# Attention phase: SP-queue start-up sequence, ordering of the first two context-transpose loads

A Trainium2 kernel in raw Bass, reviewed for correctness before it was run.

## The reference

~~~python
import numpy as np
import jax
import jax.numpy as jnp
def _softmax(x, axis=-1):
    return jax.nn.softmax(x, axis=axis)
def _gelu(x):
    return jax.nn.gelu(x, approximate=True)
def _silu(x):
    return jax.nn.silu(x)
def _sigmoid(x):
    return jax.nn.sigmoid(x)
def _layernorm(x, axis=-1, eps=1e-05):
    m = jnp.mean(x, axis=axis, keepdims=True)
    v = jnp.var(x, axis=axis, keepdims=True)
    return (x - m) / jnp.sqrt(v + eps)
def _scatter_add(tgt, idx, src, axis=0):
    return tgt.at[idx].add(src)
def _segment_sum(src, seg, n):
    return jax.ops.segment_sum(src, seg, n)
kernel_name = 'mk_perceiver_d1_seqx_r4_bc1ea7'
def setup_inputs(seed: int=0):
    np.random.seed(seed)
    _w = jnp.asarray
    def _rec_inputs():
        import jax
        import jax.numpy as jnp
        _rk = jax.random.key(seed)
        x = 7.22e-05 + 1 * jax.random.normal(jax.random.fold_in(_rk, 1), (32, 64, 256), jnp.float32)
        _lenS = 64 - jax.random.randint(jax.random.fold_in(_rk, 7), (32,), 0, max(1, 64 // 4) + 1, jnp.int32)
        _lenS2 = 1601 - jax.random.randint(jax.random.fold_in(_rk, 8), (32,), 0, max(1, 1601 // 4) + 1, jnp.int32)
        _ctx_768P = jax.random.normal(jax.random.fold_in(_rk, 11), (32, 16, 192), jnp.float32)
        _ctx_768c = jax.random.dirichlet(jax.random.fold_in(_rk, 511), 0.3 * jnp.ones((16,), jnp.float32), (32, 1601))
        _ctx_768t = jnp.einsum('bsk,bkd->bsd', _ctx_768c, _ctx_768P)
        _ctx_768t = _ctx_768t * jax.lax.rsqrt(jnp.mean(jnp.square(_ctx_768t)) + 1e-12) * 0.953939
        ctx_768 = -7.36909e-05 + 0.999899 * (_ctx_768t + 0.3 * jax.random.normal(jax.random.fold_in(_rk, 611), (32, 1601, 192), jnp.float32))
        return (x, ctx_768)
    x, ctx_768 = _rec_inputs()
    def _L0_xattn_setup():
        import jax, jax.numpy as jnp
        import numpy as np
        NUM_HEADS = 16
        HEAD_DIM = 64
        INNER = NUM_HEADS * HEAD_DIM
        QUERY_DIM = 256
        CONTEXT_DIM = 192
        SCALE = HEAD_DIM ** (-0.5)
        key = jax.random.key(seed)
        ks = jax.random.split(key, 6)
        B, NQ, NKV = (8, 256, 512)
        query = jax.random.normal(ks[0], (B, NQ, QUERY_DIM), dtype=jnp.float32)
        context = jax.random.normal(ks[1], (B, NKV, CONTEXT_DIM), dtype=jnp.float32)
        w_q = jax.random.normal(ks[2], (QUERY_DIM, INNER), dtype=jnp.float32) * QUERY_DIM ** (-0.5)
        w_kv = jax.random.normal(ks[3], (CONTEXT_DIM, 2 * INNER), dtype=jnp.float32) * CONTEXT_DIM ** (-0.5)
        w_out = jax.random.normal(ks[4], (INNER, QUERY_DIM), dtype=jnp.float32) * INNER ** (-0.5)
        b_out = jax.random.normal(ks[5], (QUERY_DIM,), dtype=jnp.float32) * 0.01
        return {'query': query, 'context': context, 'w_q': w_q, 'w_kv': w_kv, 'w_out': w_out, 'b_out': b_out}
    _L0_xattn_all = _L0_xattn_setup()
    _L0_xattn_in = {k: v for k, v in _L0_xattn_all.items() if k in ('w_q', 'w_kv', 'w_out', 'b_out')}
    del _L0_xattn_all
    def _L0_attn_setup():
        import jax, jax.numpy as jnp
        import numpy as np
        H = 256
        B = 8
        T = 512
        key = jax.random.key(seed)
        ks = jax.random.split(key, 12)
        s = 1.0 / np.sqrt(H)
        return {'x': jax.random.normal(ks[0], (B, T, H), dtype=jnp.float32), 'time_decay': jax.random.normal(ks[1], (H,), dtype=jnp.float32) * 0.1, 'time_first': jax.random.normal(ks[2], (H,), dtype=jnp.float32) * 0.1, 'time_mix_key': jax.random.uniform(ks[3], (1, 1, H), dtype=jnp.float32), 'time_mix_value': jax.random.uniform(ks[4], (1, 1, H), dtype=jnp.float32), 'time_mix_receptance': jax.random.uniform(ks[5], (1, 1, H), dtype=jnp.float32), 'Wk': jax.random.normal(ks[6], (H, H), dtype=jnp.float32) * s, 'Wv': jax.random.normal(ks[7], (H, H), dtype=jnp.float32) * s, 'Wr': jax.random.normal(ks[8], (H, H), dtype=jnp.float32) * s, 'Wo': jax.random.normal(ks[9], (H, H), dtype=jnp.float32) * s, 'bo': jax.random.normal(ks[10], (H,), dtype=jnp.float32) * 0.01}
    _L0_attn_all = _L0_attn_setup()
    _L0_attn_in = {k: v for k, v in _L0_attn_all.items() if k in ('time_decay', 'time_first', 'time_mix_key', 'time_mix_value', 'time_mix_receptance', 'Wk', 'Wv', 'Wr', 'Wo', 'bo')}
    del _L0_attn_all
    def _L0_ffn_setup():
        import jax, jax.numpy as jnp
        import numpy as np
        B, S, D = (4, 512, 256)
        N_EXPERTS, EXPERT_SIZE = (16, 64)
        WIDTH = N_EXPERTS * EXPERT_SIZE
        key = jax.random.key(seed)
        k_x, k_w1, k_w2, k_g = jax.random.split(key, 4)
        x = jax.random.normal(k_x, (B, S, D), dtype=jnp.float32)
        w1 = jax.random.normal(k_w1, (D, WIDTH), dtype=jnp.float32) / np.sqrt(D).astype(np.float32)
        b1 = jnp.zeros((WIDTH,), dtype=jnp.float32)
        w2 = jax.random.normal(k_w2, (WIDTH, D), dtype=jnp.float32) / np.sqrt(WIDTH).astype(np.float32)
        b2 = jnp.zeros((D,), dtype=jnp.float32)
        return {'x': x, 'w1': w1, 'b1': b1, 'w2': w2, 'b2': b2}
    _L0_ffn_all = _L0_ffn_setup()
    _L0_ffn_in = {k: v for k, v in _L0_ffn_all.items() if k in ('w1', 'b1', 'w2', 'b2')}
    del _L0_ffn_all
    return {'x': x, 'ctx_768': ctx_768, 'L0_xattn_w_q': _L0_xattn_in['w_q'], 'L0_xattn_w_kv': _L0_xattn_in['w_kv'], 'L0_xattn_w_out': _L0_xattn_in['w_out'], 'L0_xattn_b_out': _L0_xattn_in['b_out'], 'L0_attn_time_decay': _L0_attn_in['time_decay'], 'L0_attn_time_first': _L0_attn_in['time_first'], 'L0_attn_time_mix_key': _L0_attn_in['time_mix_key'], 'L0_attn_time_mix_value': _L0_attn_in['time_mix_value'], 'L0_attn_time_mix_receptance': _L0_attn_in['time_mix_receptance'], 'L0_attn_Wk': _L0_attn_in['Wk'], 'L0_attn_Wv': _L0_attn_in['Wv'], 'L0_attn_Wr': _L0_attn_in['Wr'], 'L0_attn_Wo': _L0_attn_in['Wo'], 'L0_attn_bo': _L0_attn_in['bo'], 'L0_ffn_w1': _L0_ffn_in['w1'], 'L0_ffn_b1': _L0_ffn_in['b1'], 'L0_ffn_w2': _L0_ffn_in['w2'], 'L0_ffn_b2': _L0_ffn_in['b2']}
def reference(x, ctx_768, L0_xattn_w_q, L0_xattn_w_kv, L0_xattn_w_out, L0_xattn_b_out, L0_attn_time_decay, L0_attn_time_first, L0_attn_time_mix_key, L0_attn_time_mix_value, L0_attn_time_mix_receptance, L0_attn_Wk, L0_attn_Wv, L0_attn_Wr, L0_attn_Wo, L0_attn_bo, L0_ffn_w1, L0_ffn_b1, L0_ffn_w2, L0_ffn_b2):
    import jax
    import jax.numpy as jnp
    def _L0_xattn_ref(query, context, w_q, w_kv, w_out, b_out):
        import jax, jax.numpy as jnp
        import numpy as np
        NUM_HEADS = 16
        HEAD_DIM = 64
        INNER = NUM_HEADS * HEAD_DIM
        QUERY_DIM = 256
        CONTEXT_DIM = 192
        SCALE = HEAD_DIM ** (-0.5)
        B, NQ, _ = query.shape
        NKV = context.shape[1]
        q = query @ w_q
        kv = context @ w_kv
        k, v = jnp.split(kv, 2, axis=-1)
        q = q.reshape(B, NQ, NUM_HEADS, HEAD_DIM).transpose(0, 2, 1, 3)
        k = k.reshape(B, NKV, NUM_HEADS, HEAD_DIM).transpose(0, 2, 1, 3)
        v = v.reshape(B, NKV, NUM_HEADS, HEAD_DIM).transpose(0, 2, 1, 3)
        scores = jnp.einsum('bhqd,bhkd->bhqk', q, k) * SCALE
        attn = jax.nn.softmax(scores, axis=-1)
        out = jnp.einsum('bhqk,bhkd->bhqd', attn, v)
        out = out.transpose(0, 2, 1, 3).reshape(B, NQ, INNER)
        return out @ w_out + b_out
    def _L0_attn_ref(x, time_decay, time_first, time_mix_key, time_mix_value, time_mix_receptance, Wk, Wv, Wr, Wo, bo):
        import jax, jax.numpy as jnp
        import numpy as np
        H = 256
        B = 8
        T = 512
        shifted = jnp.pad(x, ((0, 0), (1, 0), (0, 0)))[:, :-1]
        k_in = x * time_mix_key + shifted * (1.0 - time_mix_key)
        v_in = x * time_mix_value + shifted * (1.0 - time_mix_value)
        r_in = x * time_mix_receptance + shifted * (1.0 - time_mix_receptance)
        k = jnp.einsum('bth,oh->bto', k_in, Wk)
        v = jnp.einsum('bth,oh->bto', v_in, Wv)
        r = jax.nn.sigmoid(jnp.einsum('bth,oh->bto', r_in, Wr))
        td = jnp.exp(-jnp.exp(time_decay))
        def step(carry, kv):
            num, den = carry
            k_t, v_t = kv
            e = jnp.exp(time_first + k_t)
            out_t = (num + e * v_t) / (den + e)
            ek = jnp.exp(k_t)
            return ((td * num + ek * v_t, td * den + ek), out_t)
        init = (jnp.zeros((x.shape[0], x.shape[2]), x.dtype), jnp.zeros((x.shape[0], x.shape[2]), x.dtype))
        _, wkv = jax.lax.scan(step, init, (k.transpose(1, 0, 2), v.transpose(1, 0, 2)))
        wkv = wkv.transpose(1, 0, 2)
        return jnp.einsum('bth,oh->bto', r * wkv, Wo) + bo
    def _L0_ffn_ref(x, w1, b1, w2, b2):
        import jax, jax.numpy as jnp
        import numpy as np
        B, S, D = (4, 512, 256)
        N_EXPERTS, EXPERT_SIZE = (16, 64)
        WIDTH = N_EXPERTS * EXPERT_SIZE
        h = jax.nn.relu(jnp.einsum('bsd,dw->bsw', x, w1) + b1)
        return jnp.einsum('bsw,wd->bsd', h, w2) + b2
    x = x + _L0_xattn_ref(_layernorm(x, axis=-1), ctx_768, L0_xattn_w_q, L0_xattn_w_kv, L0_xattn_w_out, L0_xattn_b_out)
    x = x + _L0_attn_ref(_layernorm(x, axis=-1), L0_attn_time_decay, L0_attn_time_first, L0_attn_time_mix_key, L0_attn_time_mix_value, L0_attn_time_mix_receptance, L0_attn_Wk, L0_attn_Wv, L0_attn_Wr, L0_attn_Wo, L0_attn_bo)
    x = x + _L0_ffn_ref(_layernorm(x, axis=-1), L0_ffn_w1, L0_ffn_b1, L0_ffn_w2, L0_ffn_b2)
    return x
_drawn_inputs = setup_inputs
def setup_inputs(seed=0):
    import zlib
    import numpy as np
    out = dict(_drawn_inputs(seed))
    spreads = {'L0_ffn_b1': (0.0, 0.1), 'L0_ffn_b2': (0.0, 0.1)}
    factors = {'L0_xattn_b_out': 5.668,
     'L0_attn_time_decay': 5.774,
     'L0_attn_time_first': 7.222,
     'L0_attn_bo': 6.587}
    for name, (base, spread) in spreads.items():
        noise = np.random.default_rng([zlib.crc32(name.encode()), seed]).standard_normal(out[name].shape)
        drawn = base * np.exp(spread * noise) if base else spread * noise
        out[name] = jnp.asarray(drawn.astype(out[name].dtype))
    for name, factor in factors.items():
        out[name] = (out[name] * factor).astype(out[name].dtype)
    return out
~~~

## The kernel before

This version failed with a semaphore race:

~~~text
SemaphoreRace: SP (I-1289) increments semaphore 125:p2_ct_a_in from 16 to 32 and is not ordered after Activation (I-2548)'s wait for it >= 16, which can be met by SP (I-1278) (incremented it to 16) and also by this update: on hardware the wait may pass after either.
~~~

Parts that the change does not touch are left out, as marked.

~~~python
import numpy as np
import concourse.bass as bass
from concourse import mybir
from contextlib import ExitStack
F32 = mybir.dt.float32
F32R = mybir.dt.float32r
ALU = mybir.AluOpType
ACT = mybir.ActivationFunctionType
AX = mybir.AxisListType
P = 128
NB, NQ, DM = 32, 64, 256
NKV, DC = 1601, 192
NH, DH = 16, 64
INNER = NH * DH
HQ = NH * NQ
TOK = NB * NQ
TT = TOK // P
DCB = DC - P
SCALE = DH ** -0.5
EPS = 1e-5
def bits(ap):
    return ap.bitcast(F32)
# ... lines 23 to 27 left out
def project_queries(nc, x, w_q, wkT, qk_dram):
    KB = DM // P
    NC, CT = 4, TOK // 4
    CB = CT // NQ
    HP = NH // 2
    NSTG = 4
    PPB = HP // NSTG
    with ExitStack() as ctx:
        sb = lambda name, shape, dt=F32: ctx.enter_context(nc.sbuf_tensor("p1_" + name, shape, dt))
        pb = lambda name, shape: ctx.enter_context(nc.psum_tensor("p1_" + name, shape, F32))
        sem = lambda name: ctx.enter_context(nc.semaphore("p1_" + name))
# ... lines 39 to 63 left out
        NT = NC * KB
        AHEAD = KB
# ... lines 66 to 178 left out
                per = CT // P
                if n >= 2:
                    pe.wait_ge(tp_lo, n - 1)
                pe.wait_ge(xn_done, (c + 1) * per)
                for i in range(per):
                    last = nc.tensor.transpose(tp[n % 2][:, i * P:(i + 1) * P],
                                               xt[:, c * per + i, k * P:(k + 1) * P], ident[:, :])
                last.then_inc(tp_ready, 1)
            def q_pair(c, j, first):
                if first and j == 0:
                    pe.wait_ge(wq_lo_done, 1)
                    pe.wait_ge(tp_lo, AHEAD)
                if not first and isinstance(c, int) and c == 1 and j == 0:
                    pe.wait_ge(tp_lo, NT)
                if not first or j >= 2:
                    pe.wait_ge(stack_lo, c * HP + (j - 1))
                terms = [(wh, xh, k) for k in range(KB) for wh, xh in ((wq_hi, xT_hi), (wq_lo, xT_hi), (wq_hi, xT_lo))]
                for n, (w, xv, k) in enumerate(terms):
                    last = nc.tensor.matmul(qp[j % 2][:, :], w[:, k, j * P:(j + 1) * P], xv[:, k, bass.ds(c * CT, CT)],
                                            start=n == 0, stop=n == len(terms) - 1)
                last.then_inc(q_ready, 1)
            def qk_pair(c, j, first):
                pe.wait_ge(stack_lo, c * HP + (j + 1))
                if first and j == 0:
                    pe.wait_ge(wk_lo_done, 1)
                for r in range(2):
                    s = stack[:, j % 2, r, :]
                    if not first or j >= 1:
                        pe.wait_ge(evac_act, c * NH + (2 * (j - 1) + r + 1))
                        pe.wait_ge(evac_dve, c * NH + (2 * (j - 1) + r + 1))
                    h = 2 * j + r
                    for n, w in enumerate((wks_hi, wks_lo)):
                        nc.tensor.matmul(ap[r][:, :], w[:, h, 0:P], s, start=n == 0, stop=n == 1)
                    for n, w in enumerate((wks_hi, wks_lo)):
                        last = nc.tensor.matmul(bp[r][:, :], w[:, h, P:DC], s, start=n == 0, stop=n == 1)
                    last.then_inc(qk_ready, 1)
            def chunk(c, first, last):
                for j in range(HP):
                    if first and j + AHEAD < NT:
                        transposes(j + AHEAD)
                    if j + 1 < HP:
                        q_pair(c, j + 1, first)
                    elif not last:
                        q_pair(c + 1, 0, False)
                    qk_pair(c, j, first)
            for n in range(AHEAD):
                transposes(n)
            q_pair(0, 0, True)
            chunk(0, True, False)
            with pe.Fori(1, NC - 1) as c:
                chunk(c, False, False)
            chunk(NC - 1, False, True)
def newton_rstd(nc, dve, std, std_done):
    nc.vector.reciprocal(std[:, 2, :], std[:, 1, :]).then_inc(std_done, 1)
    dve.wait_ge(std_done, 2)
    nc.vector.tensor_tensor(std[:, 2, :], std[:, 2, :], std[:, 0, :], ALU.mult).then_inc(std_done, 1)
    dve.wait_ge(std_done, 3)
    nc.vector.tensor_tensor(std[:, 1, :], std[:, 1, :], std[:, 2, :], ALU.add).then_inc(std_done, 1)
    dve.wait_ge(std_done, 4)
    nc.vector.reciprocal(std[:, 2, :], std[:, 1, :]).then_inc(std_done, 1)
    dve.wait_ge(std_done, 5)
    nc.vector.tensor_scalar(std[:, 3, :], std[:, 2, :], 2.0, None, ALU.mult).then_inc(std_done, 1)
    dve.wait_ge(std_done, 6)
def attend(nc, ctx_in, ctxT_in, qk_dram, o_dram):
    G, R = 4, 32
    KT = -(-NKV // P)
    GK = KT * R
    PW = G * GK
    LG = (NKV - (G - 1) * GK) // R
    SB = HQ // P
    STEPS = SB * NB
    SPB = 2
    SPP = SPB * SB
    PPB = SB // 2
    LAG = 4
    OB = DC // R
    CW = NKV + NKV % 2
    CHALF = [(0, 802), (802, CW)]
    EDGE = (CW - 2 * 512) // 4 * 2
    CHUNKS = [(0, EDGE), (EDGE, EDGE + 512), (EDGE + 512, EDGE + 1024), (EDGE + 1024, CW)]
    S0 = 512 - EDGE
    MID = EDGE + 512
    THALF = [(0, 7), (7, KT)]
    MOVES = 16 * G * G
    with ExitStack() as ctx:
        sb = lambda name, shape, dt=F32: ctx.enter_context(nc.sbuf_tensor("p2_" + name, shape, dt))
        pb = lambda name, shape: ctx.enter_context(nc.psum_tensor("p2_" + name, shape, F32))
        sem = lambda name: ctx.enter_context(nc.semaphore("p2_" + name))
        raw = sb("raw", [P, KT, DC])
        stage = sb("stage", [P, 2 * HQ])
        nat = [sb(f"nat{i}", [P, KT, 2 * DC], F32R) for i in range(2)]
        ct_hi = [sb(f"ct_hi{i}", [P, 2, CW], F32R) for i in range(2)]
        ct_lo = [sb(f"ct_lo{i}", [P, CW], F32R) for i in range(2)]
        q_hi = [sb(f"q_hi{i}", [P, 2, HQ], F32R) for i in range(2)]
        q_lo = [sb(f"q_lo{i}", [P, 2, HQ], F32R) for i in range(2)]
        prob = sb("prob", [P, PW])
        turned = sb("turned", [P, 4, PW])
        landed = sb("landed", [P, 4, G, KT, R])
        pt_hi, pt_lo = sb("pt_hi", [P, KT, G, R], F32R), sb("pt_lo", [P, KT, G, R], F32R)
        part, o_q = sb("part", [P, DC]), sb("o_q", [P, DC])
        o_t = sb("o_t", [P, OB, SB, R])
        halfmax, negmax = sb("halfmax", [P, 2, 2]), sb("negmax", [P, 2])
        rowsum, rowtot, rinv = sb("rowsum", [P, 2, 2]), sb("rowtot", [P, 2]), sb("rinv", [P, SB])
        scores = pb("scores", [P, 2048])
        acc = [pb(f"acc{i}", [P, 512]) for i in range(2)]
        raw_in, ct_a_in, ct_b_in, qk_in = sem("raw_in"), sem("ct_a_in"), sem("ct_b_in"), sem("qk_in")
        padded = sem("padded")
        ct_a_hi_done, ct_a_done = sem("ct_a_hi_done"), sem("ct_a_done")
        ct_b_hi_done, ct_b_done = sem("ct_b_hi_done"), sem("ct_b_done")
        q_hi_done, q_done = sem("q_hi_done"), sem("q_done")
        nat_hi_done, nat_done = sem("nat_hi_done"), sem("nat_done")
        left_ready, scores_ready = sem("left_ready"), sem("scores_ready")
        halfmax_done, max_done = sem("halfmax_done"), sem("max_done")
        exp_left, exp_done = sem("exp_left"), sem("exp_done")
        rowtot_done, rinv_done = sem("rowtot_done"), sem("rinv_done")
        turned_done = sem("turned_done")
        moved = [sem("moved0"), sem("moved1")]
        pt_hi_done, pt_lo_done = sem("pt_hi_done"), sem("pt_lo_done")
        acc_ready, part_done, acc_read, o_done = sem("acc_ready"), sem("part_done"), sem("acc_read"), sem("o_done")
        stored = [sem("stored0"), sem("stored1")]
        block = ctx.enter_context(nc.Block())
        first_a = turned[:, 0, 0:CW]
        first_q = turned[:, 1:3, :].rearrange("p s n -> p (s n)")[:, 0:2 * HQ].rearrange("p (k n) -> p k n", n=HQ)
        first_b = turned[:, 3, 0:CW]
        stage_q = stage[:, :].rearrange("p (k n) -> p k n", n=HQ)
        by_step = lambda t: t.rearrange("p (i s x) -> p s i x", s=SB, x=R)
        stepped = lambda t: t.rearrange("p (s i x) -> p s i x", i=G, x=R)
        by_tile = lambda slot, t0, t1: landed[:, slot, :, t0:t1, :].rearrange("p i t x -> p t i x")
        def passes(eng, body):
            body(0, True, False)
            with eng.Fori(1, NB // SPB - 1) as r:
                body(r, False, False)
            body(NB // SPB - 1, False, True)
        @block.sync
        def _(sp):
            def load_raw(n):
                src = ctx_in[bass.ds(n, 1), :, :].rearrange("a k c -> (a k) c")
                for g in range(G):
                    tiles = KT if g < G - 1 else LG
                    rows = src[g * GK:g * GK + tiles * R, :].rearrange("(t x) c -> x t c", x=R)
                    sp.dma_start(raw[g * R:(g + 1) * R, 0:tiles, :], rows).then_inc(raw_in, 16)
                tail = (G - 1) * GK + LG * R
                sp.dma_start(raw[(G - 1) * R:(G - 1) * R + NKV - tail, LG, :], src[tail:NKV, :]).then_inc(raw_in, 16)
            def load_ct_a(n, dst=stage):
                src = ctxT_in[bass.ds(n, 1), :, :].rearrange("a c k -> (a c) k")
                sp.dma_start(dst[:, 0:NKV], src[0:P, :]).then_inc(ct_a_in, 16)
            def load_ct_b(n, dst=stage):
                src = ctxT_in[bass.ds(n, 1), :, :].rearrange("a c k -> (a c) k")
                sp.dma_start(dst[0:DCB, 0:NKV], src[P:DC, :]).then_inc(ct_b_in, 16)
                sp.dma_start(dst[DCB:P, 0:NKV], src[P:DC, :]).then_inc(ct_b_in, 16)
            def load_qk(n, dst=stage_q):
                src = qk_dram[bass.ds(n, 1), :, :].rearrange("a c n -> (a c) n")
                sp.dma_start(dst[:, 0, :], src[0:P, :]).then_inc(qk_in, 16)
                sp.dma_start(dst[0:DCB, 1, :], src[P:DC, :]).then_inc(qk_in, 16)
                sp.dma_start(dst[DCB:P, 1, :], src[P:DC, :]).then_inc(qk_in, 16)
            def move(m, par, fresh):
                sp.wait_ge(turned_done, m * 2 + 2)
                if not fresh:
                    sp.wait_ge(pt_lo_done, m * 4 - 4)
                slots = slice(2 * par, 2 * par + 2)
                for i in range(G):
                    for g in range(G):
                        dst = landed[g * R:(g + 1) * R, slots, i, :, :].rearrange("p s t x -> p s (t x)")
                        sp.dma_start(dst, turned[i * R:(i + 1) * R, slots, g * GK:(g + 1) * GK]).then_inc(moved[par], 16)
            def store(b, half):
                sp.wait_ge(o_done, b * SB + (half + 1) * (SB // 2))
                w = SB // 2
                dst = o_dram[bass.ds(b, 1), :, :].rearrange("a (k x) (i n) -> i x (a k) n", x=R, i=G)
                for i in range(G):
                    src = o_t[i * R:(i + 1) * R, :, half * w:(half + 1) * w, :].rearrange("p k s x -> p k (s x)")
                    sp.dma_start(dst[i, :, :, half * w * R:(half + 1) * w * R], src).then_inc(stored[half], 16)
            def body(r, first, last):
                for u in range(SPB):
                    n = r * SPB + u
                    begins, ends = first and u == 0, last and u == SPB - 1
                    if not begins and not ends:
                        sp.wait_ge(ct_b_done, n * 2 + 2)
                        load_ct_a(n + 1)
                    if not begins:
                        move(n * PPB - 1, 1, False)
                        store(n - 1, 0)
                    if not ends:
                        sp.wait_ge(ct_a_done, n * 2 + 4)
                        load_qk(n + 1)
                    move(n * PPB, 0, begins)
                    if not ends:
                        sp.wait_ge(nat_done, n * 2 + 2)
                        load_raw(n + 1)
                    move(n * PPB + 1, 1, begins)
                    if not begins:
                        store(n - 1, 1)
                    if not ends:
                        sp.wait_ge(q_done, n * 2 + 4)
                        load_ct_b(n + 1)
                    move(n * PPB + 2, 0, False)
            sp.wait_ge(padded, 5)
            load_ct_a(0, first_a)
            load_qk(0, first_q)
            load_ct_b(0, first_b)
            load_raw(0)
            load_ct_a(1)
            passes(sp, body)
            move(NB * PPB - 1, 1, False)
            store(NB - 1, 0)
            store(NB - 1, 1)
            for s in stored:
                sp.wait_ge(s, 16 * G * NB)
        @block.gpsimd
        def _(pool):
            nc.gpsimd.memset(first_a[:, NKV:CW], 0.0).then_inc(padded, 1)
            nc.gpsimd.memset(first_b[:, NKV:CW], 0.0).then_inc(padded, 1)
            nc.gpsimd.memset(stage[:, NKV:CW], 0.0).then_inc(padded, 1)
            nc.gpsimd.memset(prob[:, NKV:PW], 0.0).then_inc(padded, 1)
            pool.wait_ge(padded, 4)
            nc.gpsimd.memset(raw[(G - 1) * R:P, :, :], 0.0).then_inc(padded, 1)
            pool.wait_ge(padded, 5)
            def low(p, slot):
                for h, (t0, t1) in enumerate(THALF):
                    pool.wait_ge(pt_hi_done, p * 2 + (h + 1))
                    nc.gpsimd.tensor_tensor(pt_lo[:, t0:t1, :, :], by_tile(slot, t0, t1), bits(pt_hi[:, t0:t1, :, :]),
                                            ALU.subtract).then_inc(pt_lo_done, 1)
            def prepare(n, u, par, ends):
                if u in (0, 1) and not ends:
                    lo, hi = CHALF[u]
                    pool.wait_ge(ct_a_hi_done, n * 2 + (3 + u))
                    nc.gpsimd.tensor_tensor(ct_lo[1 - par][:, lo:hi], stage[:, lo:hi], bits(ct_hi[1 - par][:, 0, lo:hi]),
                                            ALU.subtract).then_inc(ct_a_done, 1)
                if u in (3, 4) and not ends:
                    pool.wait_ge(q_hi_done, n * 2 + u)
                    nc.gpsimd.tensor_tensor(stepped(q_lo[1 - par][:, u - 3, :]), by_step(stage_q[:, u - 3, :]),
                                            bits(stepped(q_hi[1 - par][:, u - 3, :])), ALU.subtract).then_inc(q_done, 1)
                if u in (6, 7) and not ends:
                    lo, hi = CHALF[u - 6]
                    pool.wait_ge(ct_b_hi_done, n * 2 + (u - 3))
                    dst = ct_hi[1 - par][DCB:P, 1, lo:hi]
                    nc.gpsimd.tensor_tensor(dst, stage[DCB:P, lo:hi], bits(dst), ALU.subtract).then_inc(ct_b_done, 1)
            def prepare_nat(n, h, par):
                t0, t1 = THALF[h]
                x = nat[par]
                pool.wait_ge(nat_hi_done, n * 2 + (h + 1))
                nc.gpsimd.tensor_tensor(x[:, t0:t1, DC:2 * DC], raw[:, t0:t1, :], bits(x[:, t0:t1, 0:DC]),
                                        ALU.subtract).then_inc(nat_done, 1)
            def body(r, first, last):
                for j in range(SPP):
                    u, n, par = j % SB, r * SPB + j // SB, j // SB
                    begins, ends = first and j < SB, last and j >= SB
                    if not (first and j < LAG):
                        low(r * SPP + (j - LAG), j % 4)
                    prepare(n, u, par, ends)
                    if u == 2 and not begins:
                        prepare_nat(n, 1, par)
                    if u == 5 and not ends:
                        prepare_nat(n + 1, 0, 1 - par)
            passes(pool, body)
            for j in range(LAG):
                low(STEPS + j - LAG, j % 4)
        @block.scalar
        def _(act):
            def half_out(p, ring, par, fresh):
                act.wait_ge(acc_ready, p + 1)
                act.wait_ge(rinv_done, p + 1)
                if not fresh:
                    act.wait_ge(acc_read, p)
                nc.scalar.activation(part[:, :], acc[par][:, DC:2 * DC], ACT.Copy, scale=rinv[:, ring:ring + 1]).then_inc(part_done, 1)
            def high(p, count, slot, fresh):
                act.wait_ge(moved[slot // 2], count)
                if not fresh:
                    act.wait_ge(acc_ready, p)
                for t0, t1 in THALF:
                    nc.scalar.activation(pt_hi[:, t0:t1, :, :], by_tile(slot, t0, t1), ACT.Copy).then_inc(pt_hi_done, 1)
            def prepare(n, u, par, ends):
                if u in (0, 1) and not ends:
                    lo, hi = CHALF[u]
                    act.wait_ge(ct_a_in, n * 16 + 32)
                    nc.scalar.activation(ct_hi[1 - par][:, 0, lo:hi], stage[:, lo:hi], ACT.Copy).then_inc(ct_a_hi_done, 1)
                if u in (3, 4) and not ends:
                    act.wait_ge(qk_in, n * 48 + 96)
                    nc.scalar.activation(stepped(q_hi[1 - par][:, u - 3, :]), by_step(stage_q[:, u - 3, :]), ACT.Copy).then_inc(q_hi_done, 1)
                if u in (6, 7) and not ends:
                    lo, hi = CHALF[u - 6]
                    act.wait_ge(ct_b_in, n * 32 + 64)
                    nc.scalar.activation(ct_hi[1 - par][:, 1, lo:hi], stage[:, lo:hi], ACT.Copy).then_inc(ct_b_hi_done, 1)
            def prepare_nat(n, h, par, fresh):
                t0, t1 = THALF[h]
                act.wait_ge(raw_in, n * 80 + 80)
                if not fresh:
                    act.wait_ge(acc_ready, n * SB - SB)
                nc.scalar.activation(nat[par][:, t0:t1, 0:DC], raw[:, t0:t1, :], ACT.Copy).then_inc(nat_hi_done, 1)
            def step(r, j, first):
                s, par = r * SPP + j, j % 2
                act.wait_ge(max_done, s + 1)
                if not (first and j == 0):
                    act.wait_ge(turned_done, s)
                for h, (lo, hi, done) in enumerate(((0, MID, exp_left), (MID, NKV, exp_done))):
                    nc.scalar.activation(prob[:, lo:hi], scores[:, S0 + lo:S0 + hi], ACT.Exp, bias=negmax[:, par:par + 1],
                                         accum_out=rowsum[:, par, h:h + 1]).then_inc(done, 1)
            def drain(r, j, first):
                if not (first and j < LAG + 1):
                    half_out(r * SPP + (j - LAG - 1), (j - LAG - 1) % SB, (j - LAG - 1) % 2, first and j == LAG + 1)
            def raise_high(r, j, first):
                if not (first and j < LAG):
                    p = r * SPP + (j - LAG)
                    high(p, (r * (SPP // 4) + j // 4) * MOVES, j % 4, first and j == LAG)
            def body(r, first, last):
                for j in range(SPP):
                    u, n, par = j % SB, r * SPB + j // SB, j // SB
                    begins, ends = first and j < SB, last and j >= SB
                    drain(r, j, first)
                    raise_high(r, j, first)
                    step(r, j, first)
                    prepare(n, u, par, ends)
                    if u == 2 and not begins:
                        prepare_nat(n, 1, par, first and j < 2 * SB)
                    if u == 5 and not ends:
                        prepare_nat(n + 1, 0, 1 - par, begins)
            act.wait_ge(ct_a_in, 16)
            nc.scalar.activation(ct_hi[0][:, 0, :], first_a, ACT.Copy).then_inc(ct_a_hi_done, 2)
            act.wait_ge(qk_in, 48)
            for k in range(2):
                nc.scalar.activation(stepped(q_hi[0][:, k, :]), by_step(first_q[:, k, :]), ACT.Copy).then_inc(q_hi_done, 1)
            act.wait_ge(ct_b_in, 32)
            nc.scalar.activation(ct_hi[0][:, 1, :], first_b, ACT.Copy).then_inc(ct_b_hi_done, 2)
            act.wait_ge(raw_in, 80)
            nc.scalar.activation(nat[0][:, :, 0:DC], raw[:, :, :], ACT.Copy).then_inc(nat_hi_done, 2)
            act.wait_ge(padded, 5)
            passes(act, body)
            for j in range(LAG + 1):
                drain(NB // SPB, j, False)
                if j < LAG:
                    raise_high(NB // SPB, j, False)
        @block.vector
        def _(dve):
            def out(p, ring, par, fresh_half):
                dve.wait_ge(part_done, p + 1)
                nc.vector.scalar_tensor_tensor(o_q[:, :], acc[par][:, 0:DC], rinv[:, ring:ring + 1], part[:, :], ALU.mult,
                                               ALU.add).then_inc(acc_read, 1)
                dve.wait_ge(acc_read, p + 1)
                if fresh_half is not None:
                    dve.wait_ge(stored[ring // (SB // 2)], fresh_half)
                nc.vector.transpose(o_t[:, :, ring, :], o_q[:, :].rearrange("p (k x) -> p k x", x=R)).then_inc(o_done, 1)
            def drain(r, j, first):
                if first and j < LAG + 1:
                    return
                k = j - LAG - 1
                ring, batch = k % SB, k // SB
                fresh = ring % (SB // 2) != 0 or (first and batch == 0)
                out(r * SPP + k, ring, k % 2, None if fresh else (r * SPB + batch) * (16 * G))
            def step(r, j, first):
                s, par = r * SPP + j, j % 2
                dve.wait_ge(left_ready, s + 1)
                nc.vector.tensor_reduce(halfmax[:, par, 0:1], scores[:, S0:S0 + MID], AX.X, ALU.max, negate=True).then_inc(halfmax_done, 1)
                dve.wait_ge(scores_ready, s + 1)
                nc.vector.tensor_reduce(halfmax[:, par, 1:2], scores[:, S0 + MID:S0 + NKV], AX.X, ALU.max,
                                        negate=True).then_inc(halfmax_done, 1)
                dve.wait_ge(halfmax_done, s * 2 + 2)
                nc.vector.tensor_tensor(negmax[:, par:par + 1], halfmax[:, par, 0:1], halfmax[:, par, 1:2], ALU.min).then_inc(max_done, 1)
                drain(r, j, first)
                dve.wait_ge(exp_done, s + 1)
                if not (first and j < 4):
                    dve.wait_ge(moved[j // 2 % 2], (r * (SPP // 4) + j // 4) * MOVES)
                nc.vector.transpose(turned[:, j % 4, :], prob[:, :]).then_inc(turned_done, 1)
                nc.vector.tensor_tensor(rowtot[:, par:par + 1], rowsum[:, par, 0:1], rowsum[:, par, 1:2], ALU.add).then_inc(rowtot_done, 1)
                dve.wait_ge(rowtot_done, s + 1)
                nc.vector.reciprocal(rinv[:, j % SB:j % SB + 1], rowtot[:, par:par + 1]).then_inc(rinv_done, 1)
            def body(r, first, last):
                for j in range(SPP):
                    step(r, j, first)
            lower = slice(DCB, P)
            dve.wait_ge(ct_a_hi_done, 2)
            nc.vector.tensor_tensor(ct_lo[0][:, :], first_a, bits(ct_hi[0][:, 0, :]), ALU.subtract).then_inc(ct_a_done, 2)
            for k in range(2):
                dve.wait_ge(q_hi_done, k + 1)
                nc.vector.tensor_tensor(stepped(q_lo[0][:, k, :]), by_step(first_q[:, k, :]), bits(stepped(q_hi[0][:, k, :])),
                                        ALU.subtract).then_inc(q_done, 1)
            dve.wait_ge(ct_b_hi_done, 2)
            nc.vector.tensor_tensor(ct_hi[0][lower, 1, :], first_b[lower], bits(ct_hi[0][lower, 1, :]), ALU.subtract).then_inc(ct_b_done, 2)
            dve.wait_ge(nat_hi_done, 2)
            nc.vector.tensor_tensor(nat[0][:, :, DC:2 * DC], raw[:, :, :], bits(nat[0][:, :, 0:DC]), ALU.subtract).then_inc(nat_done, 2)
            passes(dve, body)
            for j in range(LAG + 1):
                drain(NB // SPB, j, False)
        @block.tensor
        def _(pe):
            def step_scores(r, j, first):
                s, b, par = r * SPP + j, r * SPB + j // SB, j // SB
                if j % SB == 0:
                    pe.wait_ge(ct_a_done, b * 2 + 2)
                    pe.wait_ge(q_done, b * 2 + 2)
                    pe.wait_ge(ct_b_done, b * 2 + 2)
                q = lambda t, k: t[par][:, k, (j % SB) * P:(j % SB + 1) * P]
                for c, (lo, hi) in enumerate(CHUNKS):
                    if c % 2 == 0 and not (first and j == 0):
                        pe.wait_ge(exp_left if c == 0 else exp_done, s)
                    ct_a, ct_b, ct_al = (t[:, lo:hi] for t in (ct_hi[par][:, 0, :], ct_hi[par][:, 1, :], ct_lo[par]))
                    terms = ((q(q_hi, 0), ct_a), (q(q_lo, 0), ct_a), (q(q_hi, 0), ct_al), (q(q_hi, 1), ct_b), (q(q_lo, 1), ct_b))
                    for m, (w, x) in enumerate(terms):
                        last = nc.tensor.matmul(scores[:, S0 + lo:S0 + hi], w, x, start=m == 0, stop=m == len(terms) - 1)
                    if c == 1:
                        last.then_inc(left_ready, 1)
                last.then_inc(scores_ready, 1)
            def product(r, j, first):
# ... lines 580 to 601 left out
def attention_output(nc, w_kv, w_out, b_out, x, o_dram, resid):
    NC, CT = 4, TOK // 4
    CB, CTT = CT // NQ, CT // P
    HP = NH // 2
    DEEP = 4
    W = 2 * NQ
    with ExitStack() as ctx:
        sb = lambda name, shape, dt=F32: ctx.enter_context(nc.sbuf_tensor("p3_" + name, shape, dt))
        pb = lambda name, shape: ctx.enter_context(nc.psum_tensor("p3_" + name, shape, F32))
        sem = lambda name: ctx.enter_context(nc.semaphore("p3_" + name))
# ... lines 612 to 785 left out
def mix_and_feed(nc, channels, squares, bo, w1, b1_cols, w2, b2, resid, out):
    NC, CT = 4, TOK // 4
    CB, CTT = CT // NQ, CT // P
    KB = DM // P
    WIDTH = w1.shape[1]
    FB = WIDTH // P
    NM = 3 * KB
    BR = 33
    with ExitStack() as ctx:
        sb = lambda name, shape, dt=F32: ctx.enter_context(nc.sbuf_tensor("p4_" + name, shape, dt))
        pb = lambda name, shape: ctx.enter_context(nc.psum_tensor("p4_" + name, shape, F32))
        sem = lambda name: ctx.enter_context(nc.semaphore("p4_" + name))
# ... lines 798 to 848 left out
        LN = CTT + 7 + 1 + 5
        WS = 9
# ... lines 851 to 1229 left out
def kernel(x, ctx_768, L0_xattn_w_q, L0_xattn_w_kv, L0_xattn_w_out, L0_xattn_b_out, L0_attn_time_decay,
# ... lines 1231 to 1245 left out
    t = {name: nc.dram_tensor(f"in_{name}", a.shape, F32, kind="ExternalInput").ap() for name, a in data.items()}
    out = nc.dram_tensor("out_x", (NB, NQ, DM), F32, kind="ExternalOutput").ap()
    qk_dram = nc.dram_tensor("qk_scratch", (NB, DC, HQ), F32).ap()
    o_dram = nc.dram_tensor("o_scratch", (NB, DC, HQ), F32).ap()
# ... lines 1250 to 1252 left out
def perceiver_layer(nc, t, qk_dram, o_dram, out):
    project_queries(nc, t["x"], t["w_q"], t["wkT"], qk_dram)
    attend(nc, t["ctx"], t["ctxT"], qk_dram, o_dram)
    with nc.sbuf_tensor("resid", [P, TT, DM], F32) as resid:
# ... lines 1257 to 1259 left out
~~~

## The change

The attention phase streams each batch's transposed context and folded queries through one staging buffer. Batch 0 uses the not-yet-needed `turned` slots instead, so that batch 1's load can be issued early. The change makes SP wait until ScalarE has consumed batch 0's transposed context before it issues `load_ct_a(1)`. The second increment of `ct_a_in` is then ordered behind ScalarE's wait for the first, which the race detector had objected to.

~~~diff
--- before.py
+++ after.py
@@ -375,8 +375,9 @@
             load_ct_a(0, first_a)
             load_qk(0, first_q)
             load_ct_b(0, first_b)
             load_raw(0)
+            sp.wait_ge(ct_a_hi_done, 2)
             load_ct_a(1)
             passes(sp, body)
             move(NB * PPB - 1, 1, False)
             store(NB - 1, 0)
~~~

## The check

The check is the build for the chip, then a run in the instruction-level simulator with its race detector on. The run must end, and the outputs must be finite and agree with the reference within bounds. The ways it can end:

A. it passes
B. a data race: two accesses to the same memory (SBUF, PSUM or DRAM) that nothing orders, a PSUM bank conflict among them
C. a semaphore race: a wait that different increments can meet, or an increment or clear that is not ordered with a wait and can change what the wait sees
D. deadlock or hang: instructions wait on each other for ever, whether the build finds the cycle, the simulator stops, or the run times out
E. NaN or inf turns up in an output or on the way
F. wrong values: finite, but they differ from the reference by more than the check allows
G. a read of memory that was never written or still holds another tile's data, or an access out of bounds
H. the build refuses the kernel: no space, an operand or instruction that the hardware rules do not allow, or a check of the builder such as low-precision accumulation
I. the chip stops the program with an error

## The review, before the run

**The reported race.** `load_ct_a(0, first_a)` takes `ct_a_in` to 16 and `load_ct_a(1)` takes it to 32. ScalarE's prologue does `act.wait_ge(ct_a_in, 16)`, then an activation with `.then_inc(ct_a_hi_done, 2)`. SP now does `sp.wait_ge(ct_a_hi_done, 2)` first, so the second load follows that wait. This matters on the chip: the Trainium skill's DMA page says a later transfer's engine completions can fill an earlier wait's count when both share a semaphore.

**Does the new wait race or hang?**
- The next increment of `ct_a_hi_done` (to 3) needs `ct_a_in >= 32`, so it needs `load_ct_a(1)`, which follows the SP wait. VectorE's wait for 2 is also earlier, because ScalarE's step 0 needs `max_done >= 1`.
- The awaited activation needs only `load_ct_a(0)`, issued earlier, and the pad memset, covered by `padded >= 5`. There is no cycle.

**Other DMA semaphores, same test.**
- `ct_a_in` later: load n+1 waits for `ct_b_done >= 2n+2`. That follows Pool's batch-n `ct_b` work, which follows ScalarE's u=6,7, after its u=0,1 waits.
- `qk_in`: `load_qk(1)` (48 to 96) waits for `ct_a_done >= 4`, reached through Pool from ScalarE's u=1, after the prologue wait for 48. Later trips are the same.
- `ct_b_in`: load n+1 waits for `q_done >= 2n+4`, past all earlier ScalarE waits.
- `raw_in`: five DMAs give 80 per batch. `load_raw(n+1)` waits for `nat_done >= 2n+2`, after both halves of batch n.
- `moved[par]`: 16 DMAs give 256 per pair. Move m waits for `turned_done >= 2m+2` and `pt_lo_done >= 4m-4`. These cover VectorE's and ScalarE's waits on pair m-2.
- `stored[half]`: 64 per batch. Each store waits on `o_done`, after VectorE's `stored` wait. The final 16·4·32 = 2048 matches.

**Buffers.**
- `turned` as prologue staging: VectorE waits for `ct_a_hi_done`, `q_hi_done` and `ct_b_hi_done` before its first transpose. ScalarE's reads are therefore done.
- `stage`: ct_a, qk, ct_b and ct_a again are separated by `ct_a_done`, `q_done` and `ct_b_done`, each raised after ScalarE and Pool have read it.
- Column 1601 of `stage` is overwritten with query data by `load_qk`. It is finite and reaches only score column 1601, which max and exp exclude (`S0 + NKV`, `MID, NKV`).
- `nat`: `acc_ready >= n*SB - SB` covers the previous user of the same parity.
- `landed`, `pt_hi`, `prob`, `rowsum` and `rinv` are each released by `pt_lo_done`, `acc_ready`, `turned_done` or `part_done`.
- PSUM: scores occupy columns 224–1826. Banks 0–1 are released by `exp_left` and banks 2–3 by `exp_done`, so PE does not meet a reader.

**SP order and deadlock.** Move 4n-1 sits behind `ct_b_done >= 2n+2` (step 8n-1), which needs pairs up to 4n-3, already issued. `store(n-1, 0)` needs the VectorE drain at step 8n, which needs pair 4n-3. `store(n-1, 1)` needs the drain at step 8n+4, which needs pair 4n-1. `load_ct_b` needs step 8n+4 and pair 4n. All of these are issued earlier.

**Values.** The edit changes only when a load is issued. Sources, destinations and arithmetic are unchanged. No tensor is added, and the earlier version already built.

**Least trust.** The earlier run stopped near the start of this phase. The rest of it, the hidden `product` body and the two later phases are not vouched for by that message. A second unordered DMA increment there would surface now. None appears in the visible phase-2 code.

Chances: A 80%, B 5%, C 7%, D 2%, E 1%, F 2%, G 1%, H 1%, I 1%.

Forecast: A.

## The result

The version failed with a data race.

~~~text
RaceCondition: Serialization hazard (Pool instruction with Q7 core 4 reading SBUF partitions 64-79 then Pool instruction with Q7 core 0 reading SBUF partitions 64-79): the earlier instruction is Pool instruction #25 and engine Pool is only synchronized with Pool instructions through #22 when the current instruction issues; two Q7 cores both reading, or both writing, the same 16 SBUF partitions at the same time can corrupt data and hang the Pool engine (seen on trn2 hardware). Make the Pool engine wait for the earlier instruction's completion before it issues the current one.
Earlier instruction:
I-2133 :  PL TensorTensor wait:S[p2_pt_hi_done]>=6 out=[dt.float32r@p2_pt_lo_set+896:[[1664, 128], [1, 768]]] in=[dt.float32@p2_landed_set+3552:[[6656, 128], [32, 6], [416, 4], [1, 32]], dt.float32@p2_pt_hi_set+896:[[1664, 128], [1, 768]]] op=AluOpType.subtract  update:S[p2_pt_lo_done]++1
Current instruction:
I-2135 :  PL TensorTensor wait:S[p2_ct_b_hi_done]>=3 out=[dt.float32r@p2_ct_hi1_set+206658:[[3204, 64], [1, 802]]] in=[dt.float32@p2_stage_set+131072:[[2048, 64], [1, 802]], dt.float32@p2_ct_hi1_set+206658:[[3204, 64], [1, 802]]] op=AluOpType.subtract  update:S[p2_ct_b_done]++1
~~~

## The repair

A later version passed the same check. Against the failing version:

~~~diff
--- before.py
+++ after.py
@@ -405,20 +405,22 @@
                     nc.gpsimd.tensor_tensor(ct_lo[1 - par][:, lo:hi], stage[:, lo:hi], bits(ct_hi[1 - par][:, 0, lo:hi]),
                                             ALU.subtract).then_inc(ct_a_done, 1)
                 if u in (3, 4) and not ends:
                     pool.wait_ge(q_hi_done, n * 2 + u)
                     nc.gpsimd.tensor_tensor(stepped(q_lo[1 - par][:, u - 3, :]), by_step(stage_q[:, u - 3, :]),
                                             bits(stepped(q_hi[1 - par][:, u - 3, :])), ALU.subtract).then_inc(q_done, 1)
                 if u in (6, 7) and not ends:
                     lo, hi = CHALF[u - 6]
                     pool.wait_ge(ct_b_hi_done, n * 2 + (u - 3))
+                    pool.wait_ge(pt_lo_done, (n * SB + u - LAG) * 2 + 2)
                     dst = ct_hi[1 - par][DCB:P, 1, lo:hi]
                     nc.gpsimd.tensor_tensor(dst, stage[DCB:P, lo:hi], bits(dst), ALU.subtract).then_inc(ct_b_done, 1)
+                    pool.wait_ge(ct_b_done, n * 2 + (u - 3))
             def prepare_nat(n, h, par):
                 t0, t1 = THALF[h]
                 x = nat[par]
                 pool.wait_ge(nat_hi_done, n * 2 + (h + 1))
                 nc.gpsimd.tensor_tensor(x[:, t0:t1, DC:2 * DC], raw[:, t0:t1, :], bits(x[:, t0:t1, 0:DC]),
                                         ALU.subtract).then_inc(nat_done, 1)
             def body(r, first, last):
                 for j in range(SPP):
                     u, n, par = j % SB, r * SPB + j // SB, j // SB
@@ -503,33 +505,35 @@
             nc.scalar.activation(nat[0][:, :, 0:DC], raw[:, :, :], ACT.Copy).then_inc(nat_hi_done, 2)
             act.wait_ge(padded, 5)
             passes(act, body)
             for j in range(LAG + 1):
                 drain(NB // SPB, j, False)
                 if j < LAG:
                     raise_high(NB // SPB, j, False)
         @block.vector
         def _(dve):
-            def out(p, ring, par, fresh_half):
+            def out(p, ring, par, fresh_half, first):
                 dve.wait_ge(part_done, p + 1)
+                if not first:
+                    dve.wait_ge(o_done, p)
                 nc.vector.scalar_tensor_tensor(o_q[:, :], acc[par][:, 0:DC], rinv[:, ring:ring + 1], part[:, :], ALU.mult,
                                                ALU.add).then_inc(acc_read, 1)
                 dve.wait_ge(acc_read, p + 1)
                 if fresh_half is not None:
                     dve.wait_ge(stored[ring // (SB // 2)], fresh_half)
                 nc.vector.transpose(o_t[:, :, ring, :], o_q[:, :].rearrange("p (k x) -> p k x", x=R)).then_inc(o_done, 1)
             def drain(r, j, first):
                 if first and j < LAG + 1:
                     return
                 k = j - LAG - 1
                 ring, batch = k % SB, k // SB
                 fresh = ring % (SB // 2) != 0 or (first and batch == 0)
-                out(r * SPP + k, ring, k % 2, None if fresh else (r * SPB + batch) * (16 * G))
+                out(r * SPP + k, ring, k % 2, None if fresh else (r * SPB + batch) * (16 * G), first and k == 0)
             def step(r, j, first):
                 s, par = r * SPP + j, j % 2
                 dve.wait_ge(left_ready, s + 1)
                 nc.vector.tensor_reduce(halfmax[:, par, 0:1], scores[:, S0:S0 + MID], AX.X, ALU.max, negate=True).then_inc(halfmax_done, 1)
                 dve.wait_ge(scores_ready, s + 1)
                 nc.vector.tensor_reduce(halfmax[:, par, 1:2], scores[:, S0 + MID:S0 + NKV], AX.X, ALU.max,
                                         negate=True).then_inc(halfmax_done, 1)
                 dve.wait_ge(halfmax_done, s * 2 + 2)
                 nc.vector.tensor_tensor(negmax[:, par:par + 1], halfmax[:, par, 0:1], halfmax[:, par, 1:2], ALU.min).then_inc(max_done, 1)
~~~

## Which parts matter

Each of these was run through the same check:

- only the part of the repair at lines 414 to 416 (from `dst = ct_hi[1 - par][DCB:P, 1, lo:hi]`) of the failing version: failed with a data race ("RaceCondition: Single-core race (core 0) / WRITE(p2_o_q) without proper synchronization with prior op READ(p2_o_q) which is DVE instruction #2235, but this WRITE is only synchronized with DVE instructions through #2234. / Prior Instruction I-4298 : DVE StreamTranspose wait:S[p2_acc_read]>=252 out=[dt.float32@p2_o_t_set+96:[[1536, 128], [256, 6], [1, 32]]] in=[dt.float32@p2_o_q_set:[[192, 128], [1, 192]]]  update:S[p2_o_done]++1")
- the repair without its part at lines 414 to 416 (from `dst = ct_hi[1 - par][DCB:P, 1, lo:hi]`) of the failing version: failed with a data race, as before

## Why

**The fault.** The lines are in the Pool block and the change did not touch them. In the body, each trip with `j >= LAG` calls `low(...)` and then `prepare(...)`. `low` issues two subtracts over `pt_lo`, `landed` and `pt_hi` on all 128 partitions. For `u` 6 and 7, `prepare` then subtracts over `stage[DCB:P, lo:hi]` and `ct_hi[1 - par][DCB:P, 1, lo:hi]`. `DCB` is 64, so this one covers only partitions 64 to 127.

The message says that the 128-partition instruction reads partitions 64-79 with Q7 core 4 and the 64-partition one reads them with core 0. Two cores may then read the same 16 partitions at once. The tensors need not be shared; the hazard is over partitions.

**Placing it.** I-2133 waits for `pt_hi_done` >= 6. With `p * 2 + (h + 1)` that is p = 2, h = 1, the second half of `low(2, 2)` at j = 6. I-2135 waits for `ct_b_hi_done` >= 3. With `n * 2 + (u - 3)` that is n = 0, u = 6, in the same trip. It is the loop's first Pool instruction on fewer than 128 partitions.

**Why "through #22".** In the code, three Pool instructions lead from the second half of `low(1, 1)` to I-2133: `prepare_nat(1, 0, 1)` and the two halves of `low(2, 2)`. If I-2133 is #25, the second half of `low(1, 1)` is #22. The `ct_b_hi_done` wait is met by ScalarE at u = 6, after `high(2, ...)` has waited for `acc_ready` >= 2. That needs the products of steps 0 and 1, which presumably wait for their `pt_lo`; `product` is not printed, but the count fits. Nothing makes Pool wait for step 2's `pt_lo_done`.

**What removes it.** `pool.wait_ge(pt_lo_done, (n * SB + u - LAG) * 2 + 2)` gives 2·2+2 = 6 here, exactly the completion of I-2133. `pool.wait_ge(ct_b_done, n * 2 + (u - 3))` gives 3 here (2 from the prologue plus this one). It holds back the next trip's 128-partition `low` until the half-height instruction is done. Both wait for completion, as the message asks, so this is a cure and not a silencing. Without this part the repair fails as before. The two waits were not run apart.

**The rest of the repair.** The `out` edit does nothing for the Pool hazard, but passing needs it. With the Pool waits alone, the run stops at a write of `o_q` not ordered after I-4298, the transpose that reads it. I-4298 waits for `acc_read` >= 252, so p = 251, ring 3, which the `+96` offset in `o_t` confirms.

The trailing `drain(NB // SPB, j, False)` loop begins at p = 251. Inside `step`, a later `rowtot_done` wait separates one drain from the next. In the tail, drains follow each other directly. `part_done` for p = 252 depends on `acc_read` >= 252, which is raised before the transpose reads `o_q`. VectorE therefore knows #2234 is done but not #2235. `dve.wait_ge(o_done, p)` adds that order. The new `first` argument only skips the wait for step 0.

**What the evidence does not settle.** The line added before the failing run, `sp.wait_ge(ct_a_hi_done, 2)`, is not part of either fault. The earlier semaphore report no longer comes first, and the passing version keeps the line. Both faults sit in lines that predate it. How Pool cores are assigned when an instruction starts at partition 64 is known here only from the message.

## On a chip

The tool message says that two Q7 cores reading the same 16 partitions at once can corrupt data and hang the Pool engine, "seen on trn2 hardware", so the fault would be real on a chip. The Trainium skill's GPSIMD Engine Reference supports the overlap, since a core may start the next Pool instruction while others still run the previous one. How often the two reads would meet is not shown.

## The review in hindsight

The forecast A was wrong. The review checked semaphores and buffers across engines, but it never listed Pool's own instructions in order with their partition ranges. The step "`stage`: ct_a, qk, ct_b and ct_a again are separated by `ct_a_done`, `q_done` and `ct_b_done`" settles data dependencies only, and this hazard needs none. It was assumed without a check that neighbouring Pool instructions on unrelated tensors cannot disturb each other.

The code gave a sign. The other Pool instruction on fewer than 128 partitions in this block, the memset of `raw[(G - 1) * R:P, :, :]`, has `pool.wait_ge(padded, 4)` before it and `pool.wait_ge(padded, 5)` after it. The `[DCB:P]` subtract has neither a wait on `pt_lo_done` nor one on its own `ct_b_done`. The skill's GPSIMD page assigns each core fixed partitions, which would make both readers core 4, so the core number itself was hard to predict from it.

The buffer list also omits `part`, `o_q` and `o_t`. Following `o_q` through the trailing `drain` loop would have shown the second race: VectorE does not wait for `o_done` before the next write.

The review's analysis of the changed line holds: no later run reports that semaphore or a deadlock. Its caution that the rest of the phase was not vouched for was right. It then limited that caution to DMA increments in the visible code and put B at 5%.

## What to carry to other kernels

List each Pool block's instructions in issue order with their partition ranges. Where one that starts at a partition other than 0 stands next to a full-height one, look for a wait on the earlier instruction's completion, on both sides, even if no tensor is shared. Check trailing drain loops on their own: they can drop the waits that order buffer reuse in the main loop. A fix for an early stop says nothing about faults in lines that the earlier run had not yet reached.
